# Weight loads for the top layers cut into pieces and paced by the progress of the embedding gathers

A Trainium2 kernel in raw Bass, reviewed for correctness before it was run.

## The reference

~~~python
import numpy as np
import jax
import jax.numpy as jnp
def _softmax(x, axis=-1):
    return jax.nn.softmax(x, axis=axis)
def _gelu(x):
    return jax.nn.gelu(x, approximate=True)
def _silu(x):
    return jax.nn.silu(x)
def _sigmoid(x):
    return jax.nn.sigmoid(x)
def _layernorm(x, axis=-1, eps=1e-05):
    m = jnp.mean(x, axis=axis, keepdims=True)
    v = jnp.var(x, axis=axis, keepdims=True)
    return (x - m) / jnp.sqrt(v + eps)
def _scatter_add(tgt, idx, src, axis=0):
    return tgt.at[idx].add(src)
def _segment_sum(src, seg, n):
    return jax.ops.segment_sum(src, seg, n)
kernel_name = 'mk_dlrm_tower_d1_rec_r8_1bae0b'
def setup_inputs(seed: int=0):
    np.random.seed(seed)
    _w = jnp.asarray
    def _rec_inputs():
        import jax
        import jax.numpy as jnp
        _tk = jax.random.key(seed)
        ids = jnp.stack([jax.random.randint(jax.random.fold_in(_tk, 200 + f), (512,), 0, v, jnp.int32) for f, v in enumerate([1250, 125000, 12500, 1000, 12500, 12500, 1000, 1250, 1000, 1250, 12500, 1250, 12500, 1000, 12500, 12500, 1000, 12500, 12500, 1000, 1000, 1000, 1000, 1000, 1000, 1000])], axis=1)
        tbl_0 = 0.05 * jax.random.normal(jax.random.fold_in(_tk, 500 + 0), (1250, 128), jnp.float32)
        tbl_1 = 0.05 * jax.random.normal(jax.random.fold_in(_tk, 500 + 1), (125000, 128), jnp.float32)
        tbl_2 = 0.05 * jax.random.normal(jax.random.fold_in(_tk, 500 + 2), (12500, 128), jnp.float32)
        tbl_3 = 0.05 * jax.random.normal(jax.random.fold_in(_tk, 500 + 3), (1000, 128), jnp.float32)
        tbl_4 = 0.05 * jax.random.normal(jax.random.fold_in(_tk, 500 + 4), (12500, 128), jnp.float32)
        tbl_5 = 0.05 * jax.random.normal(jax.random.fold_in(_tk, 500 + 5), (12500, 128), jnp.float32)
        tbl_6 = 0.05 * jax.random.normal(jax.random.fold_in(_tk, 500 + 6), (1000, 128), jnp.float32)
        tbl_7 = 0.05 * jax.random.normal(jax.random.fold_in(_tk, 500 + 7), (1250, 128), jnp.float32)
        tbl_8 = 0.05 * jax.random.normal(jax.random.fold_in(_tk, 500 + 8), (1000, 128), jnp.float32)
        tbl_9 = 0.05 * jax.random.normal(jax.random.fold_in(_tk, 500 + 9), (1250, 128), jnp.float32)
        tbl_10 = 0.05 * jax.random.normal(jax.random.fold_in(_tk, 500 + 10), (12500, 128), jnp.float32)
        tbl_11 = 0.05 * jax.random.normal(jax.random.fold_in(_tk, 500 + 11), (1250, 128), jnp.float32)
        tbl_12 = 0.05 * jax.random.normal(jax.random.fold_in(_tk, 500 + 12), (12500, 128), jnp.float32)
        tbl_13 = 0.05 * jax.random.normal(jax.random.fold_in(_tk, 500 + 13), (1000, 128), jnp.float32)
        tbl_14 = 0.05 * jax.random.normal(jax.random.fold_in(_tk, 500 + 14), (12500, 128), jnp.float32)
        tbl_15 = 0.05 * jax.random.normal(jax.random.fold_in(_tk, 500 + 15), (12500, 128), jnp.float32)
        tbl_16 = 0.05 * jax.random.normal(jax.random.fold_in(_tk, 500 + 16), (1000, 128), jnp.float32)
        tbl_17 = 0.05 * jax.random.normal(jax.random.fold_in(_tk, 500 + 17), (12500, 128), jnp.float32)
        tbl_18 = 0.05 * jax.random.normal(jax.random.fold_in(_tk, 500 + 18), (12500, 128), jnp.float32)
        tbl_19 = 0.05 * jax.random.normal(jax.random.fold_in(_tk, 500 + 19), (1000, 128), jnp.float32)
        tbl_20 = 0.05 * jax.random.normal(jax.random.fold_in(_tk, 500 + 20), (1000, 128), jnp.float32)
        tbl_21 = 0.05 * jax.random.normal(jax.random.fold_in(_tk, 500 + 21), (1000, 128), jnp.float32)
        tbl_22 = 0.05 * jax.random.normal(jax.random.fold_in(_tk, 500 + 22), (1000, 128), jnp.float32)
        tbl_23 = 0.05 * jax.random.normal(jax.random.fold_in(_tk, 500 + 23), (1000, 128), jnp.float32)
        tbl_24 = 0.05 * jax.random.normal(jax.random.fold_in(_tk, 500 + 24), (1000, 128), jnp.float32)
        tbl_25 = 0.05 * jax.random.normal(jax.random.fold_in(_tk, 500 + 25), (1000, 128), jnp.float32)
        _rk = jax.random.fold_in(_tk, 7)
        r_dense_features = -0.000520686 + 1.00062 * jax.random.normal(jax.random.fold_in(_rk, 101), (512, 128), jnp.float32)
        W_top1 = 0.0405887 * jax.random.normal(jax.random.fold_in(_tk, 801), (607, 512), jnp.float32)
        W_top2 = 0.0441942 * jax.random.normal(jax.random.fold_in(_tk, 802), (512, 256), jnp.float32)
        W_top3 = 0.0625 * jax.random.normal(jax.random.fold_in(_tk, 803), (256, 1), jnp.float32)
        b_top1 = jnp.zeros((512,), jnp.float32)
        b_top2 = jnp.zeros((256,), jnp.float32)
        return (r_dense_features, ids, tbl_0, tbl_1, tbl_2, tbl_3, tbl_4, tbl_5, tbl_6, tbl_7, tbl_8, tbl_9, tbl_10, tbl_11, tbl_12, tbl_13, tbl_14, tbl_15, tbl_16, tbl_17, tbl_18, tbl_19, tbl_20, tbl_21, tbl_22, tbl_23, tbl_24, tbl_25, W_top1, b_top1, W_top2, b_top2, W_top3)
    r_dense_features, ids, tbl_0, tbl_1, tbl_2, tbl_3, tbl_4, tbl_5, tbl_6, tbl_7, tbl_8, tbl_9, tbl_10, tbl_11, tbl_12, tbl_13, tbl_14, tbl_15, tbl_16, tbl_17, tbl_18, tbl_19, tbl_20, tbl_21, tbl_22, tbl_23, tbl_24, tbl_25, W_top1, b_top1, W_top2, b_top2, W_top3 = _rec_inputs()
    def _L0_rec_setup():
        import jax, jax.numpy as jnp
        import numpy as np
        F = 26
        B, D = (2048, 128)
        _IU0, _IU1 = np.triu_indices(F + 1, k=1)
        _IU0 = jnp.asarray(_IU0)
        _IU1 = jnp.asarray(_IU1)
        key = jax.random.key(seed)
        k1, k2 = jax.random.split(key)
        dense_features = jax.random.normal(k1, (B, D), dtype=jnp.float32)
        sparse_features = jax.random.normal(k2, (B, F, D), dtype=jnp.float32)
        return {'dense_features': dense_features, 'sparse_features': sparse_features}
    _L0_rec_all = _L0_rec_setup()
    _L0_rec_in = {k: v for k, v in _L0_rec_all.items() if k in ()}
    del _L0_rec_all
    return {'r_dense_features': r_dense_features, 'ids': ids, 'tbl_0': tbl_0, 'tbl_1': tbl_1, 'tbl_2': tbl_2, 'tbl_3': tbl_3, 'tbl_4': tbl_4, 'tbl_5': tbl_5, 'tbl_6': tbl_6, 'tbl_7': tbl_7, 'tbl_8': tbl_8, 'tbl_9': tbl_9, 'tbl_10': tbl_10, 'tbl_11': tbl_11, 'tbl_12': tbl_12, 'tbl_13': tbl_13, 'tbl_14': tbl_14, 'tbl_15': tbl_15, 'tbl_16': tbl_16, 'tbl_17': tbl_17, 'tbl_18': tbl_18, 'tbl_19': tbl_19, 'tbl_20': tbl_20, 'tbl_21': tbl_21, 'tbl_22': tbl_22, 'tbl_23': tbl_23, 'tbl_24': tbl_24, 'tbl_25': tbl_25, 'W_top1': W_top1, 'b_top1': b_top1, 'W_top2': W_top2, 'b_top2': b_top2, 'W_top3': W_top3}
def reference(r_dense_features, ids, tbl_0, tbl_1, tbl_2, tbl_3, tbl_4, tbl_5, tbl_6, tbl_7, tbl_8, tbl_9, tbl_10, tbl_11, tbl_12, tbl_13, tbl_14, tbl_15, tbl_16, tbl_17, tbl_18, tbl_19, tbl_20, tbl_21, tbl_22, tbl_23, tbl_24, tbl_25, W_top1, b_top1, W_top2, b_top2, W_top3):
    import jax
    import jax.numpy as jnp
    def _L0_rec_ref(dense_features, sparse_features):
        import jax, jax.numpy as jnp
        import numpy as np
        F = 26
        B, D = (2048, 128)
        _IU0, _IU1 = np.triu_indices(F + 1, k=1)
        _IU0 = jnp.asarray(_IU0)
        _IU1 = jnp.asarray(_IU1)
        combined = jnp.concatenate([dense_features[:, None, :], sparse_features], axis=1)
        interactions = jnp.einsum('bfd,bgd->bfg', combined, combined)
        interactions_flat = interactions[:, _IU0, _IU1]
        return jnp.concatenate([dense_features, interactions_flat], axis=1)
    e = jnp.stack([tbl_0[ids[:, 0]], tbl_1[ids[:, 1]], tbl_2[ids[:, 2]], tbl_3[ids[:, 3]], tbl_4[ids[:, 4]], tbl_5[ids[:, 5]], tbl_6[ids[:, 6]], tbl_7[ids[:, 7]], tbl_8[ids[:, 8]], tbl_9[ids[:, 9]], tbl_10[ids[:, 10]], tbl_11[ids[:, 11]], tbl_12[ids[:, 12]], tbl_13[ids[:, 13]], tbl_14[ids[:, 14]], tbl_15[ids[:, 15]], tbl_16[ids[:, 16]], tbl_17[ids[:, 17]], tbl_18[ids[:, 18]], tbl_19[ids[:, 19]], tbl_20[ids[:, 20]], tbl_21[ids[:, 21]], tbl_22[ids[:, 22]], tbl_23[ids[:, 23]], tbl_24[ids[:, 24]], tbl_25[ids[:, 25]]], axis=1)
    z = _L0_rec_ref(r_dense_features, e)
    z = z.reshape(z.shape[0], -1)
    h = jnp.concatenate([z, r_dense_features], axis=1)
    h = jnp.maximum(h @ W_top1 + b_top1, 0.0)
    h = jnp.maximum(h @ W_top2 + b_top2, 0.0)
    y = h @ W_top3
    return y
_drawn_inputs = setup_inputs
def setup_inputs(seed=0):
    import zlib
    import numpy as np
    out = dict(_drawn_inputs(seed))
    spreads = {'b_top1': (0.0, 0.1), 'b_top2': (0.0, 0.1)}
    factors = {}
    for name, (base, spread) in spreads.items():
        noise = np.random.default_rng([zlib.crc32(name.encode()), seed]).standard_normal(out[name].shape)
        drawn = base * np.exp(spread * noise) if base else spread * noise
        out[name] = jnp.asarray(drawn.astype(out[name].dtype))
    for name, factor in factors.items():
        out[name] = (out[name] * factor).astype(out[name].dtype)
    return out
~~~

## The kernel before

This version passed the check below.

~~~python
import numpy as np
import concourse.bass as bass
from concourse import mybir
from contextlib import ExitStack
F32 = mybir.dt.float32
F32R = mybir.dt.float32r
I32 = mybir.dt.int32
ALU = mybir.AluOpType
ACT = mybir.ActivationFunctionType
B, D, NT = 512, 128, 26
ROWS = [1250, 125000, 12500, 1000, 12500, 12500, 1000, 1250, 1000, 1250, 12500, 1250, 12500, 1000,
        12500, 12500, 1000, 12500, 12500, 1000, 1000, 1000, 1000, 1000, 1000, 1000]
N_ONEHOT = 10
SMALL = [f for f in range(NT) if ROWS[f] == 1000]
ONEHOT = SMALL[len(SMALL) - N_ONEHOT:]
GATHERED = [f for f in range(NT) if f not in ONEHOT]
NG = len(GATHERED)
F = NT + 1
SLOTS = [0] + [f + 1 for f in GATHERED + ONEHOT]
TILES = B // 128
CHUNK = 4
CHUNKS = [(c, min(c + CHUNK, NG + 1)) for c in range(1, NG + 1, CHUNK)]
NC_T = len(CHUNKS)
R = 8
GRP = 32
HALF = GRP // 2
PAD = 5
NPAIR = F // 2
ZROWS = F + NPAIR
ZI = 9
ZC = F // ZI
ZK = ZI * NPAIR
H1, H2 = 512, 256
N1, N2 = H1 // 128, H2 // 128
COST = {"onehot": 39, "chunk": 5, "gram": 20, "dense": 10, "fold": 5, "top1": 30, "top2": 18, "top3": 5}
GATHER_COST, FIRST_GATHER, START = 12.5, 50, 57
def schedule():
    steps, now = [], START
    def add(*step):
        nonlocal now
        steps.append(step)
        now += COST[step[0]]
    def next_chunk():
        return sum(s[0] == "chunk" for s in steps)
    def gathered(q):
        tile, c = divmod(q, NC_T)
        return FIRST_GATHER + 22 + GATHER_COST * (tile * NG + CHUNKS[c][1] - 1)
    def add_chunk(tile):
        q = next_chunk()
        if q < NC_T * min(tile + 1, TILES) and gathered(q) <= now:
            add("chunk", q)
    for i in range(N_ONEHOT):
        add("onehot", i)
        add_chunk(1)
    for t in range(TILES):
        rest = [(s, t - 1) for s in ("fold", "top1", "top2", "top3")] if t else []
        while (q := next_chunk()) < NC_T * (t + 1):
            if gathered(q) <= now or not rest:
                now = max(now, gathered(q))
                add("chunk", q)
            else:
                add(*rest.pop(0))
        for step in rest:
            add(*step)
        for h in range(2):
            add("gram", t, h)
            add_chunk(t + 1)
        add("dense", t)
        add_chunk(t + 1)
    for s in ("fold", "top1", "top2", "top3"):
        add(s, TILES - 1)
    return steps
STEPS = schedule()
FLIPS = {step: n + 1 for n, step in enumerate(x for x in STEPS if x[0] == "chunk")}
XG_RING = 10
OH_RING = 16
TAB_RING = 3
WARM_UP = 8
def build(nc, tables, onehot_tables, gather_ids, onehot_ids, dense, w1z, w1d, w2, w3, b1, b2, out):
    with ExitStack() as ctx:
        def sb(name, shape, dt=F32):
            return ctx.enter_context(nc.sbuf_tensor(name, shape, dt))
        def bank(name):
            return ctx.enter_context(nc.psum_tensor(name, [128, 512], F32))
        def sem(name):
            return ctx.enter_context(nc.semaphore(name))
        xT = sb("xT", [128, TILES, 128 * F + PAD])
        tab = sb("tab", [128, TAB_RING, R, D])
        tab_ids = sb("tab_ids", [128, TAB_RING, B], I32)
        th = sb("th", [128, 2, R, D], F32R)
        tl = sb("tl", [128, 2, R, D], F32R)
        oh = sb("oh", [128, OH_RING, B], F32R)
        xg = sb("xg", [128, XG_RING, CHUNK, D])
        dnT = sb("dnT", [D, B])
        gids = sb("gids", [128, TILES * NG], I32)
        gram_sb = sb("gram_sb", [128, F, GRP])
        zfull = sb("zfull", [128, ZROWS, GRP])
        z = sb("z", [128, ZC * ZK])
        zT = sb("zT", [ZK, ZC, 128])
        w1z_sb = sb("w1z_sb", [ZK, ZC, H1])
        w1d_sb = sb("w1d_sb", [128, 2, H1])
        w2_sb = sb("w2_sb", [128, N1, H2])
        small = sb("small", [128, N2 + N1 + N2])
        w3_sb, b1_sb, b2_sb = small[:, 0:N2], small[:, N2:N2 + N1], small[:, N2 + N1:]
        h1 = sb("h1", [128, N1, 128])
        h2 = sb("h2", [128, N2, 128])
        ident = sb("ident", [128, 128])
        rowno = sb("rowno", [128, R])
        rowneg = sb("rowneg", [128, 1])
        y = sb("y", [1, B])
        acc = [bank(f"acc{i}") for i in range(2)]
        flip = [bank(f"flip{i}") for i in range(2)]
        prod = [bank(f"prod{i}") for i in range(2)]
        fold, last = bank("fold"), bank("last")
        gids_in, dense_in, w1_in, w2_in, small_in = map(sem, ("gids_in", "dense_in", "w1_in", "w2_in", "small_in"))
        first_in, first_ids_in = [sem(f"first_in{i}") for i in range(2)], sem("first_ids_in")
        tab_in = [sem(f"tab_in{i}") for i in range(TAB_RING)]
        xg_in = [sem(f"xg_in{i}") for i in range(XG_RING)]
        ident_zero, ident_ready, rowno_ready = sem("ident_zero"), sem("ident_ready"), sem("rowno_ready")
        rowneg_ready = sem("rowneg_ready")
        th_ready, tl_ready = sem("th_ready"), sem("tl_ready")
        oh_dve, oh_act, distance = sem("oh_dve"), sem("oh_act"), sem("distance")
        oh_used, oh_out = sem("oh_used"), sem("oh_out")
        flipped, flip_out = sem("flipped"), sem("flip_out")
        prod_done, prod_out_act, prod_out_dve = sem("prod_done"), sem("prod_out_act"), sem("prod_out_dve")
        pad_ready, turned, z_ready, folded, zT_ready = sem("pad_ready"), sem("turned"), sem("z_ready"), sem("folded"), sem("zT_ready")
        wd_ready, dense_ready = sem("wd_ready"), sem("dense_ready")
        top1_done, h1_act, h1_dve = sem("top1_done"), sem("h1_act"), sem("h1_dve")
        top2_done, h2_act, h2_dve = sem("top2_done"), sem("h2_act"), sem("h2_dve")
        top3_done, y_ready, y_out = sem("top3_done"), sem("y_ready"), sem("y_out")
        def tab_count(i):
            return 32 * (i // TAB_RING + (i % TAB_RING > 0))
        def gathers_through(q):
            return sum(CHUNKS[k % NC_T][1] - CHUNKS[k % NC_T][0] for k in range(q % XG_RING, q + 1, XG_RING))
        def features(t):
            return xT[:, t, 0:128 * F].rearrange("p (b f) -> p b f", f=F)
        def products_out(copy, h):
            return copy(gram_sb[:, :, HALF * h:HALF * h + HALF],
                        prod[h][:, 0:HALF * F].rearrange("p (j f) -> p f j", f=F))
        block = ctx.enter_context(nc.Block())
        @block.sync
        def _(sp):
            def load_table(i):
                if i >= TAB_RING:
                    sp.wait_ge(tl_ready, i - TAB_RING + 4)
                    sp.wait_ge(oh_dve, (R - 1) * (i - TAB_RING + 1))
                    sp.wait_ge(oh_act, i - TAB_RING + 1)
                sp.dma_start(tab_ids[:, i % TAB_RING, :],
                             onehot_ids[i:i + 1, :].to_broadcast((128, B))).then_inc(tab_in[i % TAB_RING], 16)
                sp.dma_start(tab[:, i % TAB_RING, :, :], onehot_tables[i]).then_inc(tab_in[i % TAB_RING], 16)
            sp.dma_start(gids[:, :], gather_ids).then_inc(gids_in, 16)
            for half in range(2):
                rows = slice(R // 2 * half, R // 2 * (half + 1))
                sp.dma_start(tab[:, 0, rows, :], onehot_tables[0][:, rows, :]).then_inc(first_in[half], 16)
            load_table(1)
            sp.dma_start(dnT[:, :], dense).then_inc(dense_in, 16)
            load_table(2)
            for i in range(TAB_RING, N_ONEHOT):
                load_table(i)
            sp.dma_start(w1d_sb[:, :, :], w1d).then_inc(w1_in, 16)
            sp.dma_start(w1z_sb[:, :, :], w1z).then_inc(w1_in, 16)
            sp.dma_start(w2_sb[:, :, :], w2).then_inc(w2_in, 16)
            sp.dma_start(w3_sb, w3).then_inc(small_in, 16)
            sp.dma_start(b1_sb, b1).then_inc(small_in, 16)
            sp.dma_start(b2_sb, b2).then_inc(small_in, 16)
            sp.wait_ge(y_ready, TILES)
            sp.dma_start(out, y[:, :]).then_inc(y_out, 16)
            sp.wait_ge(y_out, 16)
        @block.gpsimd
        def _(pool):
            nc.gpsimd.iota(rowno[:, :], [[1, R]], base=0, channel_multiplier=R,
                           allow_small_or_imprecise_dtypes=True).then_inc(rowno_ready, 1)
            nc.gpsimd.memset(ident[:, :], 0.0).then_inc(ident_zero, 1)
            pool.wait_ge(ident_zero, 1)
            nc.gpsimd.affine_select(out=ident[:, :], in_=ident[:, :], compare_op=ALU.not_equal, fill=1.0, base=0,
                                    pattern=[[-1, 128]], channel_multiplier=1).then_inc(ident_ready, 1)
            pool.wait_ge(gids_in, 16)
            for q in range(TILES * NC_T):
                t, (lo, hi) = q // NC_T, CHUNKS[q % NC_T]
                if q >= XG_RING:
                    pool.wait_ge(flipped, FLIPS["chunk", q - XG_RING])
                for s in range(lo, hi):
                    n = t * NG + s - 1
                    pool.indirect_dma_start(xg[:, q % XG_RING, s - lo, :], None, tables[s - 1],
                                            bass.IndirectOffsetOnAxis(ap=gids[:, n:n + 1], axis=0)
                                            ).then_inc(xg_in[q % XG_RING], 16)
        @block.scalar
        def _(act):
            def table_hi(i):
                if i:
                    act.wait_ge(tab_in[i % TAB_RING], tab_count(i))
                if i >= 2:
                    act.wait_ge(oh_used, R * (i - 1))
                for r in range(0, R, R if i else R // 4):
                    part = slice(r, r + (R if i else R // 4))
                    if i == 0:
                        act.wait_ge(first_in[r // (R // 2)], 16)
                    nc.scalar.copy(th[:, i % 2, part, :], tab[:, i % TAB_RING, part, :]).then_inc(th_ready, 1)
            def last_onehot(i):
                n = R * i + R - 1
                if n >= OH_RING:
                    act.wait_ge(oh_used, n - OH_RING + 1)
                nc.scalar.activation(oh[:, n % OH_RING, :], tab_ids[:, i % TAB_RING, :], ACT.Abs,
                                     bias=rowneg[:, :]).then_inc(distance, 1)
                act.wait_ge(distance, i + 1)
                nc.scalar.activation(oh[:, n % OH_RING, :], oh[:, n % OH_RING, :].bitcast(F32), ACT.Relu,
                                     bias=1.0, scale=-1.0).then_inc(oh_act, 1)
            act.dma_start(tab_ids[:, 0, :], onehot_ids[0:1, :].to_broadcast((128, B))).then_inc(first_ids_in, 16)
            act.wait_ge(rowno_ready, 1)
            nc.scalar.mul(rowneg[:, :], rowno[:, R - 1:R], -1.0).then_inc(rowneg_ready, 1)
            table_hi(0)
            act.wait_ge(rowneg_ready, 1)
            act.wait_ge(first_ids_in, 16)
            last_onehot(0)
            for step in STEPS:
                kind, t = step[0], step[1]
                if kind == "onehot":
                    if t + 1 < N_ONEHOT:
                        table_hi(t + 1)
                        last_onehot(t + 1)
                    act.wait_ge(oh_used, R * (t + 1))
                    nc.scalar.copy(xT[:, :, 0:128 * F].rearrange("p t (b f) -> p t b f", f=F)[:, :, :, NG + 1 + t],
                                   acc[t % 2][:, :].rearrange("p (t b) -> p t b", b=128)).then_inc(oh_out, 1)
                elif kind == "chunk":
                    tile, (lo, hi) = t // NC_T, CHUNKS[t % NC_T]
                    act.wait_ge(flipped, FLIPS[step])
                    nc.scalar.copy(features(tile)[:, :, lo:hi],
                                   flip[FLIPS[step] % 2][:, 0:128 * (hi - lo)].rearrange("p (f b) -> p b f", b=128)
                                   ).then_inc(flip_out, 1)
                elif kind == "gram" and step[2] == 0:
                    act.wait_ge(prod_done, 2 * t + 1)
                    if t:
                        act.wait_ge(turned, t)
                    products_out(nc.scalar.copy, 0).then_inc(prod_out_act, 1)
                elif kind == "top1":
                    if t == 0:
                        act.wait_ge(small_in, 48)
                    act.wait_ge(top1_done, 2 * t + 1)
                    for n in range(2):
                        nc.scalar.activation(h1[:, n, :], acc[0][:, 128 * n:128 * n + 128], ACT.Relu,
                                             bias=b1_sb[:, n:n + 1]).then_inc(h1_act, 1)
                elif kind == "top2":
                    act.wait_ge(top2_done, N2 * t + 1)
                    nc.scalar.activation(h2[:, 0, :], fold[:, 0:128], ACT.Relu, bias=b2_sb[:, 0:1]
                                         ).then_inc(h2_act, 1)
                elif kind == "top3":
                    act.wait_ge(top3_done, t + 1)
                    nc.scalar.copy(y[:, 128 * t:128 * t + 128], last[0:1, 128:256]).then_inc(y_ready, 1)
        @block.vector
        def _(dve):
            def table_lo(i, part):
                nc.vector.tensor_tensor(tl[:, i % 2, part, :], tab[:, i % TAB_RING, part, :],
                                        th[:, i % 2, part, :].bitcast(F32), ALU.subtract).then_inc(tl_ready, 1)
            def onehot_columns(i, j):
                n = R * i + j
                if n >= OH_RING:
                    dve.wait_ge(oh_used, n - OH_RING + 1)
                nc.vector.tensor_scalar(oh[:, n % OH_RING, :], tab_ids[:, i % TAB_RING, :], rowno[:, j:j + 1],
                                        None, ALU.is_equal).then_inc(oh_dve, 1)
            def build_onehot(i):
                dve.wait_ge(th_ready, i + 4)
                if i >= 2:
                    dve.wait_ge(oh_used, R * (i - 1))
                table_lo(i, slice(0, R))
                for j in range(R - 1):
                    onehot_columns(i, j)
            nc.vector.memset(xT[:, :, 128 * F:], 0.0).then_inc(pad_ready, 1)
            dve.wait_ge(rowno_ready, 1)
            dve.wait_ge(first_ids_in, 16)
            for part in range(4):
                for j in range(R // 4 * part, min(R // 4 * (part + 1), R - 1)):
                    onehot_columns(0, j)
                dve.wait_ge(th_ready, part + 1)
                table_lo(0, slice(R // 4 * part, R // 4 * (part + 1)))
            for step in STEPS:
                kind, t = step[0], step[1]
                if kind == "onehot":
                    if t + 1 < N_ONEHOT:
                        build_onehot(t + 1)
                    else:
                        dve.wait_ge(dense_in, 16)
                        nc.vector.tensor_copy(xT[:, :, 0:128 * F].rearrange("p t (b f) -> p t b f", f=F)[:, :, :, 0],
                                              dnT[:, :].rearrange("p (t b) -> p t b", b=128)).then_inc(dense_ready, 1)
                        dve.wait_ge(w1_in, 32)
                        nc.vector.tensor_tensor(w1d_sb[:, 0, :], w1d_sb[:, 0, :], w1d_sb[:, 1, :], ALU.add
                                                ).then_inc(wd_ready, 1)
                elif kind == "gram" and step[2] == 1:
                    dve.wait_ge(prod_done, 2 * t + 2)
                    products_out(nc.vector.tensor_copy, 1).then_inc(prod_out_dve, 1)
                    dve.wait_ge(prod_out_act, t + 1)
                    dve.wait_ge(prod_out_dve, t + 1)
                    nc.vector.transpose(zfull[:, 0:F, :], gram_sb[:, :, :])
                    nc.vector.transpose(zfull[:, F:ZROWS, :], gram_sb[:, 0:NPAIR, :]).then_inc(turned, 1)
                    dve.wait_ge(turned, t + 1)
                    pairs = bass.AP(zfull, GRP, [[ZROWS * GRP, 128], [(GRP + 1) * ZI, ZC], [GRP, NPAIR], [GRP + 1, ZI]])
                    nc.vector.tensor_copy(z[:, :].rearrange("p (c k i) -> p c k i", c=ZC, i=ZI), pairs
                                          ).then_inc(z_ready, 1)
                elif kind == "fold":
                    dve.wait_ge(folded, t + 1)
                    nc.vector.tensor_copy(zT[:, :, :].rearrange("p c b -> p (c b)"), fold[0:ZK, 0:128 * ZC]
                                          ).then_inc(zT_ready, 1)
                elif kind == "top1":
                    if t == 0:
                        dve.wait_ge(small_in, 48)
                    dve.wait_ge(top1_done, 2 * t + 2)
                    for n in range(2, N1):
                        nc.vector.tensor_scalar(h1[:, n, :], acc[1][:, 128 * (n - 2):128 * (n - 1)], b1_sb[:, n:n + 1], 0.0,
                                                ALU.add, ALU.max).then_inc(h1_dve, 1)
                elif kind == "top2":
                    dve.wait_ge(top2_done, N2 * t + 2)
                    nc.vector.tensor_scalar(h2[:, 1, :], last[:, 0:128], b2_sb[:, 1:2], 0.0,
                                            ALU.add, ALU.max).then_inc(h2_dve, 1)
        @block.tensor
        def _(pe):
            pe.wait_ge(ident_ready, 1)
            for _ in range(WARM_UP):
                nc.tensor.matmul(prod[0][:, 0:128], ident[:, :], ident[:, :], start=True, stop=True)
            for step in STEPS:
                kind, t = step[0], step[1]
                if kind == "onehot":
                    if t:
                        pe.wait_ge(tl_ready, t + 4)
                    if t >= 2:
                        pe.wait_ge(oh_out, t - 1)
                    for j in range(R):
                        n = R * t + j
                        if t == 0:
                            pe.wait_ge(tl_ready, j // (R // 4) + 1)
                        if j < R - 1:
                            pe.wait_ge(oh_dve, (R - 1) * t + j + 1)
                        else:
                            pe.wait_ge(oh_act, t + 1)
                        nc.tensor.matmul(acc[t % 2][:, :], th[:, t % 2, j, :], oh[:, n % OH_RING, :], start=(j == 0), stop=False)
                        nc.tensor.matmul(acc[t % 2][:, :], tl[:, t % 2, j, :], oh[:, n % OH_RING, :], start=False,
                                         stop=(j == R - 1)).then_inc(oh_used, 1)
                elif kind == "chunk":
                    tile, (lo, hi) = t // NC_T, CHUNKS[t % NC_T]
                    pe.wait_ge(xg_in[t % XG_RING], 16 * gathers_through(t))
                    if FLIPS[step] > 2:
                        pe.wait_ge(flip_out, FLIPS[step] - 2)
                    for s in range(lo, hi):
                        done = nc.tensor.transpose(flip[FLIPS[step] % 2][:, 128 * (s - lo):128 * (s - lo) + 128],
                                                   xg[:, t % XG_RING, s - lo, :], ident[:, :])
                    done.then_inc(flipped, 1)
                elif kind == "gram":
                    h = step[2]
                    if h == 0:
                        pe.wait_ge(flip_out, FLIPS["chunk", NC_T * (t + 1) - 1])
                        pe.wait_ge(oh_out, N_ONEHOT)
                        pe.wait_ge(dense_ready, 1)
                        pe.wait_ge(pad_ready, 1)
                    if t:
                        pe.wait_ge(prod_out_dve if h else prod_out_act, t)
                    for j in range(HALF):
                        for s in range(4):
                            f0 = F * (GRP * s + HALF * h + j)
                            done = nc.tensor.matmul(prod[h][GRP * s:GRP * s + GRP, F * j:F * j + F],
                                                    xT[:, t, f0:f0 + GRP], xT[:, t, f0:f0 + F], start=True, stop=True)
                    done.then_inc(prod_done, 1)
                elif kind == "dense":
                    if t == 0:
                        pe.wait_ge(w1_in, 32)
                        pe.wait_ge(wd_ready, 1)
                    for n in range(N1):
                        nc.tensor.matmul(acc[n // 2][:, 128 * (n % 2):128 * (n % 2) + 128], w1d_sb[:, 0, 128 * n:128 * n + 128],
                                         dnT[:, 128 * t:128 * t + 128], start=(n % 2 == 0), stop=False,
                                         skip_group_check=True)
                elif kind == "fold":
                    pe.wait_ge(z_ready, t + 1)
                    for c in range(ZC):
                        done = nc.tensor.transpose(fold[0:ZK, 128 * c:128 * c + 128], z[:, ZK * c:ZK * c + ZK],
                                                   ident[:, :])
                    done.then_inc(folded, 1)
                elif kind == "top1":
                    pe.wait_ge(zT_ready, t + 1)
                    for n in range(N1):
                        for c in range(ZC):
                            done = nc.tensor.matmul(acc[n // 2][:, 128 * (n % 2):128 * (n % 2) + 128],
                                                    w1z_sb[:, c, 128 * n:128 * n + 128], zT[:, c, :],
                                                    start=False, stop=(c == ZC - 1), skip_group_check=True)
                        if n % 2:
                            done.then_inc(top1_done, 1)
                elif kind == "top2":
                    if t == 0:
                        pe.wait_ge(w2_in, 16)
                    else:
                        pe.wait_ge(y_ready, t)
                    for m, out_m in enumerate((fold[:, 0:128], last[:, 0:128])):
                        for n in range(N1):
                            pe.wait_ge(h1_dve if n >= 2 else h1_act, 2 * t + n % 2 + 1)
                            done = nc.tensor.matmul(out_m, w2_sb[:, n, 128 * m:128 * m + 128],
                                                    h1[:, n, :], start=(n == 0), stop=(n == N1 - 1))
                        done.then_inc(top2_done, 1)
                elif kind == "top3":
                    if t == 0:
                        pe.wait_ge(small_in, 48)
                    for m in range(N2):
                        pe.wait_ge(h2_act if m == 0 else h2_dve, t + 1)
                    for m in range(N2):
                        done = nc.tensor.matmul(last[0:1, 128:256], w3_sb[:, m:m + 1], h2[:, m, :],
                                                start=(m == 0), stop=(m == N2 - 1))
                    done.then_inc(top3_done, 1)
def pair_rows():
    i0, i1 = np.triu_indices(F, k=1)
    row = {(a, b): D + n for n, (a, b) in enumerate(zip(i0.tolist(), i1.tolist()))}
    rows = []
    for c in range(ZC):
        for k in range(NPAIR):
            for i in range(ZI):
                a, b = SLOTS[ZI * c + i], SLOTS[(ZI * c + i + 1 + k) % F]
                rows.append(row[min(a, b), max(a, b)])
    return np.array(rows)
def kernel(**inputs):
    import concourse.bacc as _bacc
    from concourse import mybir as _mybir
    from concourse.bass_utils import run_bass_kernel_spmd as _run
    a = {n: np.asarray(v) for n, v in inputs.items()}
    ids = a["ids"].reshape(TILES, 128, NT)
    dense = a["r_dense_features"].T
    one = np.zeros((N_ONEHOT, 128 * R, D), np.float32)
    for i, f in enumerate(ONEHOT):
        one[i, :ROWS[f]] = a[f"tbl_{f}"]
    W1 = a["W_top1"]
    w1z = W1[pair_rows()]
    arrays = {f"table_{f}": a[f"tbl_{f}"] for f in GATHERED}
    arrays["onehot_tables"] = one.reshape(N_ONEHOT, 128, R, D)
    arrays["gather_ids"] = ids[:, :, GATHERED].transpose(1, 0, 2).reshape(128, TILES * NG)
    arrays["onehot_ids"] = ids[:, :, ONEHOT].transpose(2, 0, 1).reshape(N_ONEHOT, B)
    arrays["dense"] = dense
    arrays["w1z"] = w1z.reshape(ZC, ZK, H1).transpose(1, 0, 2)
    arrays["w1d"] = np.stack([W1[:D], W1[-D:]], axis=1)
    arrays["w2"] = a["W_top2"].reshape(N1, 128, H2).transpose(1, 0, 2)
    arrays["w3"] = a["W_top3"].reshape(N2, 128).T
    arrays["b1"] = a["b_top1"].reshape(N1, 128).T
    arrays["b2"] = a["b_top2"].reshape(N2, 128).T
    arrays = {n: np.ascontiguousarray(v) for n, v in arrays.items()}
    nc = _bacc.Bacc("TRN2", target_bir_lowering=False, num_devices=1)
    ap = {n: nc.dram_tensor(n, v.shape, _mybir.dt.from_np(v.dtype), kind="ExternalInput").ap()
          for n, v in arrays.items()}
    out = nc.dram_tensor("out", (1, B), _mybir.dt.float32, kind="ExternalOutput").ap()
    build(nc, [ap[f"table_{f}"] for f in GATHERED], *(ap[n] for n in (
        "onehot_tables", "gather_ids", "onehot_ids", "dense", "w1z", "w1d", "w2", "w3", "b1", "b2")), out)
    r = _run(nc, [arrays], core_ids=[0])
    return r.results[0]["out"].reshape(B, 1)
~~~

## The change

The large top-layer weights used to be loaded in three DMAs right after the one-hot tables, where they competed with the indirect gathers for the same DMA engines. This version splits `w1d`, `w1z` and `w2` into fourteen smaller pieces. The sync engine issues one piece for every two gathers, starting at gather `FIRST_PIECE = 36`, by waiting on the gather semaphores `xg_in`. The small weights and biases now go first, and each large weight gets its own semaphore, so that consumers wait only for what they read.

~~~diff
--- before.py
+++ after.py
@@ -75,8 +75,9 @@
 XG_RING = 10
 OH_RING = 16
 TAB_RING = 3
 WARM_UP = 8
+FIRST_PIECE = 36
 def build(nc, tables, onehot_tables, gather_ids, onehot_ids, dense, w1z, w1d, w2, w3, b1, b2, out):
     with ExitStack() as ctx:
         def sb(name, shape, dt=F32):
             return ctx.enter_context(nc.sbuf_tensor(name, shape, dt))
@@ -111,9 +112,9 @@
         acc = [bank(f"acc{i}") for i in range(2)]
         flip = [bank(f"flip{i}") for i in range(2)]
         prod = [bank(f"prod{i}") for i in range(2)]
         fold, last = bank("fold"), bank("last")
-        gids_in, dense_in, w1_in, w2_in, small_in = map(sem, ("gids_in", "dense_in", "w1_in", "w2_in", "small_in"))
+        gids_in, dense_in, w1d_in, w1z_in, w2_in, small_in = map(sem, ("gids_in", "dense_in", "w1d_in", "w1z_in", "w2_in", "small_in"))
         first_in, first_ids_in = [sem(f"first_in{i}") for i in range(2)], sem("first_ids_in")
         tab_in = [sem(f"tab_in{i}") for i in range(TAB_RING)]
         xg_in = [sem(f"xg_in{i}") for i in range(XG_RING)]
         ident_zero, ident_ready, rowno_ready = sem("ident_zero"), sem("ident_ready"), sem("rowno_ready")
@@ -156,14 +157,20 @@
             sp.dma_start(dnT[:, :], dense).then_inc(dense_in, 16)
             load_table(2)
             for i in range(TAB_RING, N_ONEHOT):
                 load_table(i)
-            sp.dma_start(w1d_sb[:, :, :], w1d).then_inc(w1_in, 16)
-            sp.dma_start(w1z_sb[:, :, :], w1z).then_inc(w1_in, 16)
-            sp.dma_start(w2_sb[:, :, :], w2).then_inc(w2_in, 16)
             sp.dma_start(w3_sb, w3).then_inc(small_in, 16)
             sp.dma_start(b1_sb, b1).then_inc(small_in, 16)
             sp.dma_start(b2_sb, b2).then_inc(small_in, 16)
+            pieces = [(w1d_sb[:, :, 128 * n:128 * n + 128], w1d[:, :, 128 * n:128 * n + 128], w1d_in) for n in range(N1)]
+            pieces += [(w1z_sb[:, c, 256 * n:256 * n + 256], w1z[:, c, 256 * n:256 * n + 256], w1z_in)
+                       for c in range(ZC) for n in range(2)]
+            pieces += [(w2_sb[:, n, :], w2[:, n, :], w2_in) for n in range(N1)]
+            for k, (to, piece, landed) in enumerate(pieces):
+                g = FIRST_PIECE + 2 * k
+                q = NC_T * (g // NG) + g % NG // CHUNK
+                sp.wait_ge(xg_in[q % XG_RING], 16 * (gathers_through(q) - CHUNK + g % CHUNK))
+                sp.dma_start(to, piece).then_inc(landed, 16)
             sp.wait_ge(y_ready, TILES)
             sp.dma_start(out, y[:, :]).then_inc(y_out, 16)
             sp.wait_ge(y_out, 16)
         @block.gpsimd
@@ -280,9 +287,9 @@
                     else:
                         dve.wait_ge(dense_in, 16)
                         nc.vector.tensor_copy(xT[:, :, 0:128 * F].rearrange("p t (b f) -> p t b f", f=F)[:, :, :, 0],
                                               dnT[:, :].rearrange("p (t b) -> p t b", b=128)).then_inc(dense_ready, 1)
-                        dve.wait_ge(w1_in, 32)
+                        dve.wait_ge(w1d_in, 16 * N1)
                         nc.vector.tensor_tensor(w1d_sb[:, 0, :], w1d_sb[:, 0, :], w1d_sb[:, 1, :], ALU.add
                                                 ).then_inc(wd_ready, 1)
                 elif kind == "gram" and step[2] == 1:
                     dve.wait_ge(prod_done, 2 * t + 2)
@@ -358,9 +365,8 @@
                                                     xT[:, t, f0:f0 + GRP], xT[:, t, f0:f0 + F], start=True, stop=True)
                     done.then_inc(prod_done, 1)
                 elif kind == "dense":
                     if t == 0:
-                        pe.wait_ge(w1_in, 32)
                         pe.wait_ge(wd_ready, 1)
                     for n in range(N1):
                         nc.tensor.matmul(acc[n // 2][:, 128 * (n % 2):128 * (n % 2) + 128], w1d_sb[:, 0, 128 * n:128 * n + 128],
                                          dnT[:, 128 * t:128 * t + 128], start=(n % 2 == 0), stop=False,
@@ -371,8 +377,10 @@
                         done = nc.tensor.transpose(fold[0:ZK, 128 * c:128 * c + 128], z[:, ZK * c:ZK * c + ZK],
                                                    ident[:, :])
                     done.then_inc(folded, 1)
                 elif kind == "top1":
+                    if t == 0:
+                        pe.wait_ge(w1z_in, 16 * 2 * ZC)
                     pe.wait_ge(zT_ready, t + 1)
                     for n in range(N1):
                         for c in range(ZC):
                             done = nc.tensor.matmul(acc[n // 2][:, 128 * (n % 2):128 * (n % 2) + 128],
@@ -381,9 +389,9 @@
                         if n % 2:
                             done.then_inc(top1_done, 1)
                 elif kind == "top2":
                     if t == 0:
-                        pe.wait_ge(w2_in, 16)
+                        pe.wait_ge(w2_in, 16 * N1)
                     else:
                         pe.wait_ge(y_ready, t)
                     for m, out_m in enumerate((fold[:, 0:128], last[:, 0:128])):
                         for n in range(N1):
~~~

## The check

The check is the build for the chip, then a run in the instruction-level simulator with its race detector on. The run must end, and the outputs must be finite and agree with the reference within bounds. The ways it can end:

A. it passes
B. a data race: two accesses to the same memory (SBUF, PSUM or DRAM) that nothing orders, a PSUM bank conflict among them
C. a semaphore race: a wait that different increments can meet, or an increment or clear that is not ordered with a wait and can change what the wait sees
D. deadlock or hang: instructions wait on each other for ever, whether the build finds the cycle, the simulator stops, or the run times out
E. NaN or inf turns up in an output or on the way
F. wrong values: finite, but they differ from the reference by more than the check allows
G. a read of memory that was never written or still holds another tile's data, or an access out of bounds
H. the build refuses the kernel: no space, an operand or instruction that the hardware rules do not allow, or a check of the builder such as low-precision accumulation
I. the chip stops the program with an error

## The review, before the run

**Numbers.** `NG` is 16, `CHUNKS` is four chunks of four, `NC_T` is 4 and `XG_RING` is 10, so q runs from 0 to 15. `pieces` has 4 + 6 + 4 = 14 entries, so g runs 36, 38, ..., 62. The expression for q reduces to g // 4, which gives 9 to 15. `gathers_through(q)` is 4 for q = 9 and 8 for q = 10 to 15.

**Pacing waits on `xg_in` (least trusted).** The line is `sp.wait_ge(xg_in[q % XG_RING], 16 * (gathers_through(q) - CHUNK + g % CHUNK))`.
- For g = 36 the value is 0, which is trivially met.
- For g = 40, 44, ..., 60 the value is 64 on slots 0 to 5. That is the full total of the slot's first use. The second use is issued only after `pool.wait_ge(flipped, ...)`, and PE flips only after its own wait for 64. The set of increments is therefore fixed.
- For g = 38 the value is 32 on slot 9, while four gathers of q = 9 each add 16 to that semaphore. Pool issues all four with no wait between them.
- For g = 42, 46, ..., 62 the value is 96 on slots 0 to 5. That is 64 from the first use plus 32 out of another four gathers in flight.

Seven waits therefore ask for half of what four concurrent DMAs post. Any two gathers can meet such a wait, or parts of all four, since each DMA's +16 comes from engines finishing independently. The Trainium skill's "DMA: Bandwidth & Descriptors" says that DMAs from one queue do not complete in order and that in-flight DMAs should not share a semaphore when a partial count is awaited.

No SBUF data hangs on these waits, because SP never reads `xg`, so values would still be right. The ambiguity is in the semaphore itself, and a detector that tracks which increments meet a wait would report it. The old code never did this: every DMA wait asked for all that had been issued (`16 * gathers_through(t)`, `tab_count(i)`, 48 on `small_in`). It even gave the two halves of table 0 separate `first_in` semaphores on one queue. The open question is whether the detector treats one Pool queue as FIFO.

**Counts on the new semaphores.** `w1d_in` gets 4 × 16 = 64 against `16 * N1` = 64. `w1z_in` gets 6 × 16 = 96 against `16 * 2 * ZC` = 96. `w2_in` gets 64 against 64. All are full totals, hence safe.

**Weights against readers.** DVE adds the `w1d_sb` halves after the full `w1d_in`. PE reads `w1d_sb[:, 0, :]` after `wd_ready`, which covers the DMAs transitively, so dropping the direct wait in "dense" is safe. PE reads `w1z_sb` only in "top1", after its new wait, and `w2_sb` in "top2". Later tiles follow in PE order.

**Deadlock.** DVE blocks on `w1d_in` in its last one-hot step. The fourth `w1d` piece needs two gathers of q = 10, which need chunk 0 flipped. By `schedule()`, chunk 0 follows one-hot step 1 (135 ≥ 122). The last piece needs q = 15, hence chunk 5 flipped, which follows one-hot step 7. None of these depends on DVE passing its wait. `dense_ready` is raised before that wait. SP reaches the pieces after `load_table(9)`, whose waits concern table 6. There is no cycle.

**Shapes and bounds.** `w1z` is [117, 3, 512], cut at 256 columns for each c. `w1d` is [128, 2, 512], cut at 128. `w2` is [128, 4, 256], cut by n. Source and destination slices match, cover everything once and do not overlap.

**Uninitialised reads and numerics.** Every weight element is loaded before use, and the arithmetic and PSUM groups are unchanged.

**Build.** There is one more semaphore, and no more SBUF or PSUM. A wait for zero is an ordinary form.

Chances: A 0.25, B 0.03, C 0.66, D 0.02, E 0.005, F 0.01, G 0.005, H 0.015, I 0.005.

Forecast: C

## The result

The version failed with a semaphore race.

~~~text
SemaphoreRace: SP (I-101) waits for semaphore $121 xg_in9 >= 32, which can be met by Pool (I-248) (incremented it to 16), Pool (I-251) (incremented it to 32) and also by Pool (I-254) (incremented it to 48), Pool (I-257) (incremented it to 64): on hardware the wait may pass after either.
~~~

## The repair

A later version passed the same check. Against the failing version:

~~~diff
--- before.py
+++ after.py
@@ -76,7 +76,6 @@
 OH_RING = 16
 TAB_RING = 3
 WARM_UP = 8
-FIRST_PIECE = 36
 def build(nc, tables, onehot_tables, gather_ids, onehot_ids, dense, w1z, w1d, w2, w3, b1, b2, out):
     with ExitStack() as ctx:
         def sb(name, shape, dt=F32):
@@ -166,9 +165,8 @@
                        for c in range(ZC) for n in range(2)]
             pieces += [(w2_sb[:, n, :], w2[:, n, :], w2_in) for n in range(N1)]
             for k, (to, piece, landed) in enumerate(pieces):
-                g = FIRST_PIECE + 2 * k
-                q = NC_T * (g // NG) + g % NG // CHUNK
-                sp.wait_ge(xg_in[q % XG_RING], 16 * (gathers_through(q) - CHUNK + g % CHUNK))
+                if k:
+                    sp.wait_ge(pieces[k - 1][2], 16 * sum(p[2] is pieces[k - 1][2] for p in pieces[:k]))
                 sp.dma_start(to, piece).then_inc(landed, 16)
             sp.wait_ge(y_ready, TILES)
             sp.dma_start(out, y[:, :]).then_inc(y_out, 16)
~~~

## Which parts matter

Each of these was run through the same check:

- only the part of the repair at lines 169 to 171 (from `g = FIRST_PIECE + 2 * k`) of the failing version: passed the check

## Why

The fault is the pacing wait that the change added on the sync engine:

`sp.wait_ge(xg_in[q % XG_RING], 16 * (gathers_through(q) - CHUNK + g % CHUNK))`

With `FIRST_PIECE = 36`, `NG` = 16, `NC_T` = 4 and `CHUNK` = 4, the trips work out as follows.

- k = 0: g = 36 and q = 9. `gathers_through(9)` is 4, so the wait asks for 0 and passes at once.
- k = 1: g = 38 and q = 9 again. The wait asks for 16 × (4 − 4 + 2) = 32 on `xg_in[9]`.

The second trip is the wait in the message, `xg_in9 >= 32`. Chunk 9 is the only user of ring slot 9, and its four gathers each add 16 to that semaphore. Pool issues them in `for s in range(lo, hi)` with no wait between them. For q below `XG_RING` there is not even the `flipped` wait in front of the chunk.

Four DMAs can thus be in flight on one semaphore while SP waits for half of their sum. In the simulator's order Pool I-248 and I-251 bring it to 32, and I-254 and I-257 bring it to 48 and 64. Nothing orders the first two completions before the last two, so another set of completions can make up the 32. The formula meant "the first two gathers of this chunk", but a count does not say which gathers it counted.

The same arithmetic gives six more half-chunk waits: g = 42, 46, 50, 54, 58 and 62 ask for 96 on slots 0 to 5, where 64 is settled and four more gathers are open. The tool printed only the first case. The waits with g a multiple of 4 from 40 on ask for 64 on slots 0 to 5. That is the full first use, and the second use is issued only after PE has waited for those 64 and signalled `flipped`. No separate run tests those waits.

The repair replaces the two lines that compute g and q and the wait itself. From the second piece on, SP waits for the previous piece's own semaphore:

`sp.wait_ge(pieces[k - 1][2], 16 * sum(p[2] is pieces[k - 1][2] for p in pieces[:k]))`

The sum counts every piece issued so far on that semaphore, so the wait asks for all that is outstanding. The next piece is issued only afterwards, so one weight piece is in flight at a time and only one set of increments can meet each wait. DVE and PE still wait for the totals 64 on `w1d_in`, 96 on `w1z_in` and 64 on `w2_in`.

This is a cure: the ambiguous count is gone, and no wait on a gather semaphore is left on SP. It also changes the pacing. Pieces now follow one another instead of following the gathers. The first one starts as soon as SP reaches it, as it did in the failing version, where its wait asked for 0. What that does to speed is not shown.

The run of the part at lines 169 to 171 alone passed, so those lines decide. Deleting `FIRST_PIECE = 36` only removes a constant that is no longer used.

A repair that still paces the pieces by the gathers, in coarser steps, would wait for whole chunks, `16 * gathers_through(q)`, so that the count is always everything issued on the slot. That is not run.

## On a chip

The race is real on a chip, since the Trainium skill's "DMA: Bandwidth & Descriptors" says that a partial count with several DMAs in flight on one semaphore does not tell which data has landed. By the code it would do no harm to values: SP never reads `xg`, and every weight consumer waits for the full total of its own semaphore. An early or late pass would only shift when a weight piece is issued; no chip run is shown.

## The review in hindsight

The review was right, in both the place and the letter. The deciding step was to put numbers into the wait trip by trip: "For g = 38 the value is 32 on slot 9, while four gathers of q = 9 each add 16 to that semaphore. Pool issues all four with no wait between them." That is the wait in the message, with the same semaphore and the same value.

It also kept two things apart that are easy to merge. No data depends on the wait, so values stay right, yet the semaphore count is still ambiguous and is reported as such.

It left one question open, whether the detector treats one Pool queue as FIFO. The message settles it for this wait: four gathers from Pool alone were enough for a report. The pair of `first_in` semaphores in the older code, which the review cited, already pointed that way, because it keeps apart two DMAs of one queue that are awaited separately.

## What to carry to other kernels

When a change adds a new waiter to a semaphore that several DMAs share, list the increments that can be in flight before the count is reached and require the wait to ask for all of them. A wait for "the first two of four" DMAs is ambiguous even when one engine issues all four in order, if it does not wait between them. This holds also for waits used only for pacing, where no data depends on the result. To follow progress in finer steps, use a semaphore per step, or issue the next DMA only after the full count of the previous one.
